# A change to a kernel

A Trainium2 kernel in raw Bass. Each change is traced through the code before it is run; then its result is given, and at the end why.

## The inputs

From the reference program:

~~~python
kernel_name = 'mk_adaln_d1_jaxref_r8_37b329'
~~~

The reference program's inputs, by name, type and shape:

~~~text
L0_attn_x: float32 [8, 512, 128]
L0_attn_Wq: float32 [128, 128]
L0_attn_bq: float32 [128]
L0_attn_Wk: float32 [128, 128]
L0_attn_bk: float32 [128]
L0_attn_Wv: float32 [128, 128]
L0_attn_bv: float32 [128]
L0_attn_Wo: float32 [128, 128]
L0_attn_bo: float32 [128]
L0_attn_gamma: float32 [128]
L0_attn_beta: float32 [128]
L0_ffn_router: float32 [128, 8]
L0_ffn_experts_gate: float32 [8, 128, 64]
L0_ffn_experts_up: float32 [8, 128, 64]
L0_ffn_experts_down: float32 [8, 64, 128]
L0_ffn_shared_gate: float32 [128, 128]
L0_ffn_shared_up: float32 [128, 128]
L0_ffn_shared_down: float32 [128, 128]
L0_c: float32 [8, 128]
L0_wmod: float32 [128, 768]
~~~

## The kernel

This version passes the check below. Parts that the changes do not touch are left out, as marked.

~~~python
from contextlib import ExitStack
import numpy as np
import concourse.bass as bass
from concourse import mybir
F32 = mybir.dt.float32
BF16 = mybir.dt.bfloat16
ALU = mybir.AluOpType
ACT = mybir.ActivationFunctionType
AX_X = mybir.AxisListType.X
P = 128
B = 8
T = 512
TT = T // P
C = 128
H = 16
DH = C // H
GH = 4
G = H // GH
# ... lines 19 to 24 stand in the diff
FB = E * DE // P
MB = FB + 1
VC = 32
EPS = 1e-5
# ... lines 29 to 39 stand in the diff
SELECT_AFTER = (3, 7, 9)
SELECTS = len(SELECT_AFTER)
EXTRA = {
    0: {0: [("mod0", "first"), ("xin", "next")], 2: [("wdb", "prev")], 3: [("uev", "")], 5: [("xs", "next")],
        6: [("xn", "next")], 10: [("o", "")], 18: [("msplit", "cur")], 22: [("xt", "next"), ("mod1", "first")],
        24: [("max", "cur")]},
    1: {0: [("q", "next")], 7: [("k", "next")], 8: [("msplit", "cur")], 9: [("uev", "")], 10: [("xres", "prev")],
        11: [("o", "")], 13: [("ot", "prev")], 14: [("mod2", "first")], 16: [("y", "prev"), ("ystat", "prev")],
        19: [("yn", "prev")], 20: [("mod3", "first")], 21: [("yg", "prev")], 23: [("max", "cur")],
        26: [("x2", "prev"), ("mod4", "first")], 28: [("stack", "next")], 29: [("v", "next")]},
    2: {0: [("centre0", "first")], 2: [("x2stat", "prev")], 3: [("uev", "")], 5: [("x2n", "prev")],
        8: [("x2t", "prev")], 13: [("lg", "prev")], 15: [("route", "prev"), ("g0", "prev")], 18: [("prob", "prev")],
        20: [("msplit", "cur")], 21: [("above", "prev"), ("u0", "prev"), ("rank", "prev")], 23: [("g1", "prev")],
        24: [("o", "")], 26: [("u1", "prev")], 27: [("g2", "prev")],
        28: [("centre1", "first"), ("ct", "prev"), ("u2", "prev")], 29: [("max", "cur")]},
    3: {0: [("uev", "")], 2: [("c0", "prev")], 6: [("g3", "prev")], 9: [("c1", "prev")], 10: [("u3", "prev")],
        15: [("g4", "prev")], 16: [("u4", "prev")], 23: [("c2", "prev")], 25: [("down0", "prev")],
        28: [("c3", "prev"), ("down1", "prev")],
        29: [("max", "cur"), ("msplit", "cur"), ("down2", "prev"), ("down3", "prev"), ("o", ""), ("down4", "prev"), ("fin", "prev")]},
}
LAST = ["y", "ystat", "yn", "yg", "x2", "x2stat", "x2n", "x2t", "lg", "route", "prob", "above", "rank", "g0", "g1",
        "u0", "ct", "g2", "u1", "g3", "u2", "c0", "g4", "u3", "u4", "c1", "down0", "c2", "down1", "down2", "c3",
# ... lines 62 to 71 stand in the diff
            [5, 5, 9, 11, 17, 20, 25, 26, 28, 29]]
LATER = {
    "dve": {(0, "msplit", 0): 4, (0, "o", 0): 6, (0, "s1", 3): -2, (0, "s1", 5): -1, (0, "s1", 6): -1, (1, "k", 0): 2,
        (1, "msplit", 0): 12, (1, "s1", 6): 1, (1, "s1", 8): 1, (1, "s1", 10): 1, (1, "x2", 0): -3, (2, "g", 0): 2,
        (2, "g", 2): 3, (2, "msplit", 0): 8, (2, "s1", 4): -2, (2, "u", 2): 8, (2, "x2stat", 0): -3,
        (3, "fin", 0): 6, (3, "g", 4): -3, (3, "s1", 2): 2, (3, "s1", 7): -3, (3, "s1", 8): 12, (3, "s1", 9): 8,
        (3, "s1", 10): 4, (3, "u", 3): -4, (3, "u", 4): 4},
    "pool": {(0, "s2", 9): 8, (1, "k", 0): 4, (1, "ot", 0): 4, (1, "s2", 7): 4, (2, "s2", 3): 4, (2, "s2", 9): 1,
        (2, "x2stat", 0): 1, (3, "c", 0): -1, (3, "c", 1): 7},
    "act": {(0, "max", 0): 4, (0, "s2", 2): -1, (0, "s2", 3): 1, (0, "s2", 6): 2, (0, "s2", 7): 1, (0, "s2", 9): 9,
        (2, "ct", 0): -2, (2, "x2t", 0): -1, (3, "c", 0): 2, (3, "s2", 6): 1, (3, "s2", 9): 3},
}
def numbered(name):
    return (name[:-1], int(name[-1])) if name[-1].isdigit() and name != "x2" else (name, 0)
def slots(has_prev, has_cur, has_next, engine=None):
    live = {"prev": has_prev, "cur": has_cur, "next": has_next, "first": not has_prev}
    last = not has_cur
    later = LATER.get(engine, {})
    out = []
    def put(s, k, rank, name, a):
        at = STEPS * s + k + later.get((s, name, a), 0)
        out.append((min(at, STEPS * G - 1), rank, len(out), (s, name, a)))
    for s in range(G):
        s1 = has_cur
        s2 = has_cur if s > 0 else has_prev
# ... lines 97 to 113 left out
    if last:
        out += [(G - 1, *numbered(name)) for name in LAST]
    return out
PROLOGUE = [(0, *numbered(name)) for name in (
    "xin", "xs", "cond", "xn", "late", "xt", "q", "spread", "k", "stack", "v", "gates0", "gates1", "gates2", "gates3")]
# ... lines 119 to 129 stand in the diff
        return (before if it == 0 else 0) + misc_uses(it).index(task)
    before += len(misc_uses(0))
    each = len(misc_uses(1))
    if isinstance(it, int) and it >= LOOP[1]:
        before += (LOOP[1] - 1) * each + (len(misc_uses(B - 1)) if it == B else 0)
        return before + misc_uses(it).index(task)
    return it * each + (before - each + misc_uses(1).index(task))
def v_use(b):
    return misc_at(b - 1, (s_of(b - 1, "v"), "v", 0))
# ... lines 139 to 144 stand in the diff
    for m, v in waits:
        need(eng, m, v)
def walk(eng, engine, run):
    for task in PROLOGUE:
        run(-1, *task)
    for task in slots(False, True, True, engine):
        run(0, *task)
    for it in range(*LOOP):
        for task in slots(True, True, True, engine):
            run(it, *task)
    for task in slots(True, True, False, engine):
        run(B - 1, *task)
    for task in slots(True, False, False, engine):
# ... lines 158 to 166 stand in the diff
        def bank(name):
# ... lines 168 to 176 stand in the diff
        wg, wu = sb("wg", [P, MB * P]), sb("wu", [P, MB * P])
        wd = sb("wd", [P, MB, C])
        w_router = sb("w_router", [P, E])
        bq_col, bk_col = sb("bq_col", [P, 1]), sb("bk_col", [P, 1])
        bv_col, bv_rep = sb("bv_col", [P, 1]), sb("bv_rep", [P, P])
        bo_rest, bo_parts = sb("bo_rest", [P, PARTS, C]), sb("bo_parts", [P, T], BF16)
        ones_bf = sb("ones_bf", [P, P], BF16)
        wo_sum, wo_mean, bo_sum, bo_mean = (sb(x, [P, 1]) for x in ("wo_sum", "wo_mean", "bo_sum", "bo_mean"))
        bo_row, gamma_row, beta_row = (sb(x, [P, C]) for x in ("bo_row", "gamma_row", "beta_row"))
        wmod_sb = sb("wmod_sb", [P, 6 * C])
        cond_sb, cond_t, cond_s = (sb(x, [B, P]) for x in ("cond_sb", "cond_t", "cond_s"))
        cond_T = sb("cond_T", [P, B])
# ... lines 189 to 195 stand in the diff
        pick = sb("pick", [P, FB, 2, DE], BF16)
        neg_half = sb("neg_half", [P, TT])
        zero_row = sb("zero_row", [1, 512], BF16)
        x_in, x_n = sb("x_in", [P, TT, C]), sb("x_n", [P, TT, C])
        h1T = sb("h1T", [P, T])
# ... lines 201 to 206 stand in the diff
        probs = [sb(f"probs{i}", [P, GH, P_LEN]) for i in range(2)]
        u_sb = sb("u_sb", [P, T])
        denom = sb("denom", [P, TT * GH])
        o_tok = sb("o_tok", [P, TT, C])
        oT = sb("oT", [P, T])
        x_res, x2, x2_n = (sb(x, [P, TT, C]) for x in ("x_res", "x2", "x2_n"))
# ... lines 213 to 217 left out
        y_sq, square = sb("y_sq", [P, TT]), sb("square", [P, TT, C])
        wd_b = sb("wd_b", [P, MB, C])
        lmax, esum, erec = (sb(x, [P, TT]) for x in ("lmax", "esum", "erec"))
        logit, expo, rank, coef, coef_rest = (
            sb(x, [P, TT, E]) for x in ("logit", "expo", "rank", "coef", "coef_rest"))
        prob = sb("prob", [P, TT, 2 * E])
        above = sb("above", [P, TT, E, E])
        coef_parts = sb("coef_parts", [P, TT, P], BF16)
# ... lines 226 to 231 stand in the diff
        rows_in = sem("rows_in")
        ffn_in = sem("ffn_in")
        cond_in = sem("cond_in")
# ... lines 235 to 237 left out
        ct_step = sem("ct_step")
        cond_mm = sem("cond_mm")
        centred, bias_mm, wd_ready = sem("centred"), sem("bias_mm"), sem("wd_ready")
# ... lines 241 to 248 left out
        misc_written, misc_read = sem("misc_written"), sem("misc_read")
        stacked = [sem(f"stacked{g}") for g in range(G)]
        s1_written, s1_reduced = sem("s1_written"), sem("s1_reduced")
# ... lines 252 to 258 left out
        y_written, y_scaled, y_gamma, x2_ready = (sem(x) for x in ("y_written", "y_scaled", "y_gamma", "x2_ready"))
# ... lines 260 to 262 left out
        weighted = sem("weighted")
        gate_written, tanh_ready, gate_read = sem("gate_written"), sem("tanh_ready"), sem("gate_read")
        up_written, up_read = sem("up_written"), sem("up_read")
# ... lines 266 to 273 stand in the diff
        BO_ROWS = PART_ROW * (PARTS - 1) + 1
        BIAS_STEPS = 6 + 2 * PARTS
        def tok(dram, b):
# ... lines 277 to 281 left out
        def first(it):
            return isinstance(it, int) and it == -1
        def last(it):
            return isinstance(it, int) and it == B
# ... lines 286 to 292 stand in the diff
            return s2_bank[0] if last(it) else gate_bank
        @block.sync
        def _(sp):
            sp.dma_start(x_in[:, :, :], tok(x, 0)).then_inc(x_in_ready, 16)
            sp.dma_start(cond_sb[:, :], cond).then_inc(cond_in, 16)
            sp.dma_start(wmod_sb[:, :], wmod).then_inc(cond_in, 16)
            for dst, src in ((wq, Wq), (wk, Wk), (wv, Wv)):
                sp.dma_start(dst[:, :], src).then_inc(qkv_in, 16)
            sp.dma_start(bq_col[:, :], bq.unsqueeze(1)).then_inc(qkv_in, 16)
            sp.dma_start(bk_col[:, :], bk.unsqueeze(1)).then_inc(qkv_in, 16)
# ... lines 303 to 314 stand in the diff
                    sp.dma_start(x_res[:, :, :], tok(x, it - 1)).then_inc(xres_in, 16)
                if name == "stack":
                    sp.wait_ge(const_done, 1)
                    for g in range(G):
                        need(sp, stacked[g], it * (16 * Q_DMAS) + 16 * Q_DMAS)
# ... lines 320 to 331 stand in the diff
                    if isinstance(it, int) and it < 0:
                        load_stacks(0, 1)
                if name == "load" and s < 2:
# ... lines 335 to 337 left out
                if name == "max":
                    sp.wait_ge(misc_read, misc_at(it, (s, "max", 0)) + 1)
# ... lines 340 to 349 left out
        def _(pool):
# ... lines 351 to 356 left out
            for m in (ident, ident_bf):
                final = nc.gpsimd.affine_select(out=m[:, :], in_=m[:, :], compare_op=ALU.not_equal, fill=1.0,
                                               base=0, pattern=[[-1, P]], channel_multiplier=1)
            final = nc.gpsimd.affine_select(out=causal[:, :], in_=causal[:, :], compare_op=ALU.is_ge, fill=MASKED,
                                           base=0, pattern=[[-1, P]], channel_multiplier=1)
            final.then_inc(const_done, 1)
            def late_constants():
# ... lines 364 to 367 left out
                for va in v_aug:
                    final = nc.gpsimd.memset(va[:, :, :, :], 0.0)
                final.then_inc(const_step, 1)
                pool.wait_ge(const_step, 2)
                for va in v_aug:
                    final = nc.gpsimd.memset(va[:, :, :, DH:DH + 1], 1.0)
# ... lines 374 to 390 left out
            def run(it, s, name, a):
                if name == "xs":
                    inv_std("x", x_mv, x_ve, x_rstd, it + 2)
                if name == "xn" and not first(it):
                    need_all(pool, (const_done, 1), (x_rstd, it + 2))
                    for t in range(TT):
                        final = nc.gpsimd.tensor_scalar(x_n[:, t, :], x_in[:, t, :], mean_var["x"][:, t, 0:1],
# ... lines 398 to 401 left out
                if name == "wdb":
                    need(pool, down_written, it - 1)
                    pool.wait_ge(gates_read, 4)
                    pool.wait_ge(ct_step, 14)
                    pool.wait_ge(ffn_in, 16 * FFN_DMAS)
                    nc.gpsimd.tensor_tensor(wd_b[:, :, :], wd[:, :, :],
                                            gate_b[:, it - 1, :].unsqueeze(1).to_broadcast([P, MB, C]),
# ... lines 409 to 415 stand in the diff
                if name == "k" and not first(it):
                    split_rest(it, (s, "k", 0), k_parts, k_rest, k_second, k_split)
                if name == "s2" and a in SELECT_AFTER:
# ... lines 419 to 423 left out
                    else:
                        at = P_AT[0] if a == SELECT_AFTER[0] else P_AT[2]
# ... lines 426 to 460 left out
        def _(act):
# ... lines 462 to 482 left out
            def run(it, s, name, a):
# ... lines 484 to 502 left out
                if name == "s2":
# ... lines 504 to 507 left out
                    src = s2_bank[u % 2][:, :]
                    if a < 8:
                        at = P_AT[j]
                        dst = pr[:, h, at:at + 512]
                    else:
                        dst = pr[:, h:h + 2, P_AT[2]:P_AT[2] + 256]
                        src = src.rearrange("p (a b) -> p a b", a=2)
# ... lines 515 to 523 left out
                if name == "max":
# ... lines 525 to 527 left out
                    nc.scalar.activation(max_rows[:, :], misc_bf[0:PARTS * GH * TT, 0:P], ACT.Copy).then_inc(misc_read, 1)
                if name == "ot":
                    act.wait_ge(misc_written, misc_at(it, (s, "ot", 0)) + 1)
                    nc.scalar.activation(oT[:, :], misc[:, :], ACT.Copy).then_inc(misc_read, 1)
                if name == "x2t":
                    act.wait_ge(misc_written, misc_at(it, (s, "x2t", 0)) + 1)
                    nc.scalar.activation(h2T[:, :], misc[:, :], ACT.Identity, scale=mod_cols[:, 3, it - 1].unsqueeze(1),
                                         bias=mod_cols[:, 2, it - 1].unsqueeze(1)).then_inc(misc_read, 1)
# ... lines 536 to 548 stand in the diff
                    act.wait_ge(misc_read, misc_at(it, (s_of(it, "lg"), "lg", 0)) + 1)
                    nc.scalar.activation(expo[:, :, :], logit[:, :, :], ACT.Exp).then_inc(expo_ready, 1)
                if name == "ct":
                    act.wait_ge(misc_written, misc_at(it, (s, "ct", 0)) + 1)
                    nc.scalar.activation(coef_T[:, :], misc_bf[:, 0:T], ACT.Copy).then_inc(misc_read, 1)
                if name == "c" and not last(it):
                    act.wait_ge(misc_written, misc_at(it, (s, "c", a)) + 1)
# ... lines 556 to 564 left out
        def _(dve):
            nc.vector.memset(k_stack[64:MROWS, :, :].rearrange("p h t -> p (h t)").bitcast(F32),
                             float(np.array([0xBF80BF80], np.uint32).view(np.float32)[0])).then_inc(minus_ones, 1)
            def condition():
                dve.wait_ge(ct_step, 1)
                nc.vector.scalar_tensor_tensor(cond_s[:, :], cond_t[:, :], 1.0, cond_sb[:, :], ALU.add,
                                               ALU.mult).then_inc(ct_step, 1)
# ... lines 572 to 579 stand in the diff
                nc.vector.tensor_copy(cond_rep[:, :, :], cond_T[:, :].unsqueeze(2).to_broadcast([P, B, P])).then_inc(ct_step, 1)
            def gates(i):
                dve.wait_ge(cond_mm, 3 + i)
                gate, banks = ((gate_a, s1_bank), (gate_b, s2_bank))[i // 2]
                half = B // 2
                nc.vector.tensor_copy(gate[:, half * (i % 2):half * (i % 2 + 1), :],
                                      banks[i % 2][:, 0:half * C].rearrange("p (b c) -> p b c", b=half)).then_inc(gates_read, 1)
            def modulation(i):
                gate, at = (gate_a, gate_b)[i // 2 % 2], 6 + 4 * (i // 2)
# ... lines 589 to 642 left out
            def normalise(key, dst, src, rstd_sem, norm_sem, b1):
                dve.wait_ge(rstd_sem, b1)
                for t in range(TT):
                    final = nc.vector.tensor_scalar(dst[:, t, :], src[:, t, :], mean_var[key][:, t, 0:1],
# ... lines 647 to 661 left out
            def run(it, s, name, a):
# ... lines 663 to 676 left out
                    normalise("x", x_n, x_in, x_rstd, x_norm, 1)
                if name == "q":
                    rest_of(it, name, bq_col, q_parts, q_rest, q_first, q_split)
# ... lines 680 to 694 stand in the diff
                    if g == 0 and not (isinstance(it, int) and it == 0):
                        dve.wait_ge(misc_written, misc_at(it, (s_of(it, "ot"), "ot", 0)) + 1)
                    view = misc[:, :].rearrange("p (c v) -> p c v", v=VC)
                    nc.vector.reciprocal(denom[:, :].unsqueeze(2), view[:, :, DH:DH + 1]).then_inc(denom_ready, 1)
                    dve.wait_ge(denom_ready, it * G + (s - 1))
                    nc.vector.tensor_tensor(
                        o_tok[:, :, GH * DH * g:GH * DH * (g + 1)].rearrange("p t (h d) -> p t h d", h=GH),
                        misc[:, :].rearrange("p (t h v) -> p t h v", t=TT, h=GH)[:, :, :, 0:DH],
                        denom[:, :].rearrange("p (t h) -> p t h", t=TT).unsqueeze(3).to_broadcast([P, TT, GH, DH]),
# ... lines 704 to 715 stand in the diff
                if name == "x2n":
                    normalise("x2", x2_n, x2, x2_rstd, x2_norm, it)
                if name == "route":
                    dve.wait_ge(misc_written, misc_at(it, (s_of(it, "lg"), "lg", 0)) + 1)
                    lg = misc_tok[:, :, 0:E]
                    nc.vector.reduce_max(lmax[:, :], lg, AX_X).then_inc(lmax_ready, 1)
# ... lines 722 to 736 left out
                if name == "above":
# ... lines 738 to 741 left out
                    nc.vector.tensor_tensor(above[:, :, :, :], others, own, ALU.is_gt).then_inc(route_step, 1)
                if name == "rank":
                    r0 = it * ROUTE_STEPS - ROUTE_STEPS
                    dve.wait_ge(route_step, r0 + 5)
                    nc.vector.reduce_sum(rank[:, :, :], above[:, :, :, :], AX_X).then_inc(route_step, 1)
                    dve.wait_ge(route_step, r0 + 6)
                    nc.vector.scalar_tensor_tensor(coef[:, :, :], rank[:, :, :], 1.5, prob[:, :, 0:E], ALU.is_lt,
# ... lines 749 to 765 stand in the diff
                    dve.wait_ge(down_written, it)
                    nc.vector.tensor_tensor(out_sb[:, :, :], down_of(it)[:, :].rearrange("p (t c) -> p t c", t=TT),
                                            x2[:, :, :], ALU.add).then_inc(gate_read, 1)
            walk(dve, "dve", run)
        @block.tensor
        def _(pe):
            def condition():
                pe.wait_ge(const_done, 1)
                pe.wait_ge(ct_step, 2)
# ... lines 775 to 781 stand in the diff
                pe.wait_ge(ct_step, 6)
                half = B // 2
                for b in range(half):
# ... lines 785 to 789 left out
            def take_misc(it, task):
                need(pe, misc_read, misc_at(it, task))
            def transposes(dst, src, idn):
                for t in range(TT):
                    final = nc.tensor.transpose(dst[:, P * t:P * (t + 1)], src(t), idn[:, :])
                return final
            def run(it, s, name, a):
# ... lines 797 to 812 left out
                if name in ("q", "k"):
                    take_misc(it, (s, name, 0))
                    nc.tensor.matmul(misc[:, :], (wq if name == "q" else wk)[:, :], h1T[:, :],
                                     start=True, stop=True).then_inc(misc_written, 1)
                if name == "v":
                    take_misc(it, (s, "v", 0))
                    for t in range(TT):
                        final = nc.tensor.matmul(misc_tok[:, t, :], h1T[:, P * t:P * (t + 1)], wv[:, :],
# ... lines 821 to 842 stand in the diff
                    if a == 0:
                        pe.wait_ge(max_landed, it * (16 * G) + 16 * s)
                    need(pe, exp_done, it * (G * U2) + (u - 1))
                    dst, at = s2_bank[u % 2], 0
                    for h, j in S2_UNITS[a]:
                        w = T - P * j
                        hh = GH * g + h
                        final = nc.tensor.matmul(dst[:, at:at + w], k_stack[0:MROWS, hh, P * j:P * (j + 1)],
# ... lines 851 to 853 left out
                if name == "pv":
# ... lines 855 to 861 left out
                    for h in range(GH):
                        final = nc.tensor.matmul(pv_bank[VC * h:VC * (h + 1), P * j:T], v_aug[(it - (n < 0)) % 2][:, j, GH * g + h, :],
# ... lines 864 to 872 left out
                if name == "o":
                    pe.wait_ge(u_ready, it * G + (s - 1))
                    take_misc(it, (s, "o", 0))
                    transposes(misc, lambda t: u_sb[:, P * t:P * (t + 1)], ident).then_inc(misc_written, 1)
                if name == "ot":
                    take_misc(it, (s, "ot", 0))
                    transposes(misc, lambda t: o_tok[:, t, :], ident).then_inc(misc_written, 1)
# ... lines 880 to 890 stand in the diff
                    pe.wait_ge(x2_norm, it)
                    take_misc(it, (s, "x2t", 0))
                    transposes(misc, lambda t: x2_n[:, t, :], ident).then_inc(misc_written, 1)
                if name == "lg":
                    take_misc(it, (s, "lg", 0))
                    for t in range(TT):
                        final = nc.tensor.matmul(misc_tok[:, t, 0:E], h2T[:, P * t:P * (t + 1)], w_router[:, :],
                                                start=True, stop=True)
                    final.then_inc(misc_written, 1)
                if name == "ct":
                    pe.wait_ge(coef_split, it)
                    take_misc(it, (s, "ct", 0))
                    transposes(misc_bf, lambda t: coef_parts[:, t, :], ident_bf).then_inc(misc_written, 1)
# ... lines 904 to 911 stand in the diff
                        pe.wait_ge(s1_reduced, it * (G * U1))
                    else:
                        pe.wait_ge(gate_read, it * GATE_USES + (max(a - 1, 0) - GATE_USES))
# ... lines 915 to 930 stand in the diff
                                     start=True, stop=True).then_inc(misc_written, 1)
# ... lines 932 to 938 stand in the diff
                            pe.wait_ge(exp_done, it * (G * U2))
                        nc.tensor.matmul(down_of(it)[:, :], zero_row[:, 0:P], zero_row[:, :], start=True, stop=False)
                    elif last(it):
                        pe.wait_ge(misc_read, misc_at(it, (s, "c", a - 1)) + 1)
# ... lines 943 to 968 left out
~~~

## The check

Each version is built for the chip and then run in the instruction-level simulator with its race detector on. The run must end, and the outputs must be finite and agree with the reference within bounds. A version can fail by a data race, a semaphore race, a deadlock, NaN or inf, wrong values, a read of memory that it has not written, or a refusal by the build. The simulator fills memory that was never written with NaN and refuses most reads of bytes that still belong to an earlier tile.

## Change 1, to the kernel above

~~~diff
--- before.py
+++ after.py
@@ -19,6 +19,9 @@
 PARTS = 3
 KROWS = PARTS * PARTS * DH
 MROWS = KROWS + PARTS
+HALF = P // 2
+K_SLOTS = 2 * PARTS - 1
+ROTATIONS = (1, 2, 0)
 SROWS = PARTS * DH
 E = 8
 DE = 64
@@ -29,11 +32,10 @@
 SCALE = DH ** -0.5
 NEXT_UP = 1.1 * 2.0 ** -24
 MASKED = -3.0e38
-S1_UNITS = ([(h, 1, 3) for h in range(GH)] + [(h, 1, 2) for h in range(GH)]
-            + [(0, 2, 1), (2, 2, 1)] + [(0, 4, 0)])
+S1_PAIRS = [((0,), 3), ((2,), 3), ((0,), 2), ((2,), 2), ((0, 2), 1), ((0, 2), 0)]
 S2_UNITS = ([[(h, 0)] for h in range(GH)] + [[(h, 3), (h, 1)] for h in range(GH)]
             + [[(0, 2), (1, 2)], [(2, 2), (3, 2)]])
-U1, U2 = len(S1_UNITS), len(S2_UNITS)
+U1, U2 = 2 * len(S1_PAIRS), len(S2_UNITS)
 P_AT = {0: 0, 3: 512, 1: 640, 2: 1024}
 P_LEN = 1280
 PV_ORDER = [(0, 1), (1, 2), (3, 2), (2, 3)]
@@ -62,10 +64,10 @@
         "down3", "down4", "fin"]
 PV_STEPS = [[23, 0, 2, 4], [26, 2, 8, 8], [27, 0, 3, 3], [29, 0, 1, 1]]
 STEPS = 30
-S1_STEPS = [[0, 0, 7, 10, 12, 13, 14, 16, 16, 17, 21],
-            [0, 0, 2, 5, 8, 10, 12, 13, 17, 19, 19],
-            [0, 0, 2, 6, 8, 10, 12, 16, 19, 24, 27],
-            [0, 0, 2, 4, 6, 8, 10, 17, 19, 25, 27]]
+S1_STEPS = [[0, 7, 12, 14, 16, 21],
+            [0, 2, 8, 12, 17, 19],
+            [0, 2, 8, 12, 19, 27],
+            [0, 2, 6, 10, 19, 27]]
 S2_STEPS = [[1, 9, 10, 12, 14, 14, 16, 17, 21, 22],
             [5, 6, 12, 15, 16, 17, 17, 19, 20, 24],
             [1, 1, 2, 5, 9, 11, 18, 23, 24, 26],
@@ -119,11 +121,11 @@
 KINDS = {-1: PROLOGUE, 0: slots(False, True, True), **{b: slots(True, True, True) for b in range(1, B - 1)},
          B - 1: slots(True, True, False), B: slots(True, False, False)}
 LOOP = (1, B - 1)
-MISC_TASKS = ("o", "ot", "x2t", "lg", "ct", "c", "xt", "q", "k", "v", "max")
+MISC_TASKS = ("o", "ot", "u", "x2t", "lg", "ct", "c", "xt", "q", "k", "v", "max")
 def misc_uses(kind):
-    return [x for x in KINDS[kind] if x[1] in MISC_TASKS]
-def s_of(it, task):
-    return next(s for s, name, _ in KINDS[it if isinstance(it, int) else 1] if name == task)
+    return [x for x in KINDS[kind] if x[1] in MISC_TASKS and (kind, x[1]) != (B, "u")]
+def s_of(it, task, a=0):
+    return next(s for s, name, i in KINDS[it] if (name, i) == (task, a))
 def misc_at(it, task):
     before = len(misc_uses(-1))
     if isinstance(it, int) and it <= 0:
@@ -139,6 +141,11 @@
 def need(eng, sem, value):
     if not isinstance(value, int) or value > 0:
         eng.wait_ge(sem, value)
+def hidden_made(eng, it, a, up_read, misc_read):
+    if it == B:
+        eng.wait_ge(up_read, a + 1)
+    elif it > 0:
+        eng.wait_ge(misc_read, misc_at(it, (s_of(it, "u", a), "u", a)) + 1)
 def need_all(eng, const, *waits):
     waits = [(m, v if isinstance(v, int) else eng.to_reg(v)) for m, v in waits]
     eng.wait_ge(*const)
@@ -158,9 +165,8 @@
         run(B, *task)
 def block_kernel(nc, x, Wq, bq, Wk, bk, Wv, bv, Wo, bo, gamma, beta, router, w_gate, w_up, w_down,
                  sh_gate, sh_up, sh_down, cond, wmod, out):
-    q_scr = nc.dram_tensor("q_scr", [P, PARTS, T], BF16, kind="Internal").ap()
-    k_scr = [nc.dram_tensor(f"k_scr{r}", [P, PARTS, T], BF16, kind="Internal").ap()
-             for r in range(PARTS)]
+    q_scr = nc.dram_tensor("q_scr", [H, PARTS * DH, T], BF16, kind="Internal").ap()
+    k_scr = nc.dram_tensor("k_scr", [H, K_SLOTS * DH, T], BF16, kind="Internal").ap()
     with ExitStack() as ctx:
         def sb(name, shape, dt=F32):
             return ctx.enter_context(nc.sbuf_tensor(name, shape, dt))
@@ -168,9 +174,9 @@
             return ctx.enter_context(nc.psum_tensor(name, [P, 512], F32))
         def sem(name):
             return ctx.enter_context(nc.semaphore(name))
-        s1_bank = [bank("s1_bank0"), bank("s1_bank1")]
+        s1_bank = [bank(f"s1_bank{i}") for i in range(3)]
         s2_bank = [bank("s2_bank0"), bank("s2_bank1")]
-        pv_bank, misc, gate_bank, up_bank = (bank(x) for x in ("pv_bank", "misc", "gate_bank", "up_bank"))
+        pv_bank, misc, gate_bank = (bank(x) for x in ("pv_bank", "misc", "gate_bank"))
         misc_tok = misc[:, :].rearrange("p (t c) -> p t c", t=TT)
         misc_bf = misc[:, :].bitcast(BF16)
         wq, wk, wv, wo = (sb(x, [P, C]) for x in ("wq", "wk", "wv", "wo"))
@@ -189,7 +195,6 @@
         cond_rep = sb("cond_rep", [P, B, P])
         mod_cols = sb("mod_cols", [P, 4, B])
         gate_a, gate_b = sb("gate_a", [P, B, C]), sb("gate_b", [P, B, C])
-        gate_sign, gate_abs = sb("gate_sign", [P, B, C]), sb("gate_abs", [P, B, C])
         gamma_a, beta_a = sb("gamma_a", [P, B, C]), sb("beta_a", [P, B, C])
         ident, ident_bf = sb("ident", [P, P]), sb("ident_bf", [P, P], BF16)
         causal = sb("causal", [P, P], BF16)
@@ -201,6 +206,7 @@
         q_parts, k_parts = sb("q_parts", [P, PARTS, T], BF16), sb("k_parts", [P, PARTS, T], BF16)
         q_rest, k_rest = sb("q_rest", [P, T]), sb("k_rest", [P, T])
         q_stack, k_stack = sb("q_stack", [P, H, T], BF16), sb("k_stack", [P, H, T], BF16)
+        q_odd, k_odd = sb("q_odd", [P, H // 2, T], BF16), sb("k_odd", [P, H // 2, T], BF16)
         v_aug = [sb(f"v_aug{i}", [P, TT, H, VC]) for i in range(2)]
         row_max = [sb(f"row_max{i}", [P, PARTS, GH, TT]) for i in range(2)]
         max_rows = sb("max_rows", [PARTS * GH * TT, P], BF16)
@@ -226,6 +232,9 @@
         coef_T = sb("coef_T", [P, T], BF16)
         tanh_sb, silu_sb = sb("tanh_sb", [P, T]), sb("silu_sb", [P, T])
         hidden = sb("hidden", [P, MB, T])
+        gate_sign, gate_abs = (
+            hidden[:, :, :].rearrange("p m t -> p (m t)")[:, B * C * i:B * C * (i + 1)].rearrange("p (b c) -> p b c", c=C)
+            for i in range(2))
         coef_sb = sb("coef_sb", [P, T])
         out_sb = sb("out_sb", [P, TT, C])
         qkv_in = sem("qkv_in")
@@ -266,8 +275,8 @@
         down_written, stored = sem("down_written"), sem("stored")
         block = ctx.enter_context(nc.Block())
         QKV_DMAS, ROW_DMAS, FFN_DMAS = 5, 4, 11
-        Q_DMAS = 2 * PARTS
-        SCR_DMAS = 1 + 1 + 2 * (PARTS - 1)
+        Q_DMAS = 4 * PARTS
+        SCR_DMAS = PARTS + K_SLOTS
         GATE_USES = MB + 1
         ROUTE_STEPS = 6
         PART_ROW = 32
@@ -286,7 +295,7 @@
         def gate_of(it, a):
             return s1_bank[0] if last(it) and a % 2 else gate_bank
         def up_of(it, a):
-            return s1_bank[1] if last(it) and a % 2 else up_bank
+            return s1_bank[1 + a % 2] if last(it) else misc
         def silu_of(it, a):
             return coef_sb if last(it) and a % 2 else silu_sb
         def down_of(it):
@@ -303,12 +312,17 @@
             def load_stacks(it, g, written=scr_written):
                 need(sp, s2_written, it * (G * U2) + U2 * (g + 1 - G))
                 need(sp, written, it * (16 * SCR_DMAS) + 16 * SCR_DMAS)
-                heads = slice(GH * g, GH * g + GH)
-                for r in range(PARTS):
-                    rows = slice(SROWS * r, SROWS * (r + 1))
-                    for stack, scr in ((q_stack, q_scr), (k_stack, k_scr[r])):
-                        src = scr.rearrange("(h d) s t -> (d s) h t", d=DH)
-                        sp.dma_start(stack[rows, heads, :], src[:, heads, :]).then_inc(stacked[g], 16)
+                heads, pair = slice(GH * g, GH * g + GH), slice(GH // 2 * g, GH // 2 * g + GH // 2)
+                for i, r in enumerate(ROTATIONS):
+                    rows = slice(SROWS * i, SROWS * (i + 1))
+                    odd_parts = min(PARTS, HALF // DH - PARTS * i)
+                    odd_rows = slice(HALF + SROWS * i, HALF + SROWS * i + DH * odd_parts)
+                    for stack, odd, scr, at in ((q_stack, q_odd, q_scr, 0), (k_stack, k_odd, k_scr, DH * r)):
+                        sp.dma_start(stack[rows, heads, :],
+                                     scr[heads, at:at + SROWS, :].rearrange("h r t -> r h t")).then_inc(stacked[g], 16)
+                        sp.dma_start(odd[odd_rows, pair, :],
+                                     scr[GH * g + 1:GH * g + GH:2, at:at + DH * odd_parts, :]
+                                     .rearrange("h r t -> r h t")).then_inc(stacked[g], 16)
             def run(it, s, name, a):
                 if name == "xres":
                     need(sp, x2_ready, it - 1)
@@ -320,12 +334,12 @@
                     for rows, done in (((slice(0, P // G), first_written), (slice(P // G, P), scr_written))
                                        if first(it) else ((slice(0, P), scr_written),)):
                         sp.wait_ge(q_split, it + 2)
-                        sp.dma_start(q_scr[rows], q_parts[rows]).then_inc(done, 16)
+                        at = slice(rows.start // DH, rows.stop // DH)
+                        for i in range(PARTS):
+                            sp.dma_start(q_scr[at, DH * i:DH * (i + 1), :], q_parts[rows, i, :]).then_inc(done, 16)
                         sp.wait_ge(k_split, it + 2)
-                        sp.dma_start(k_scr[0][rows], k_parts[rows]).then_inc(done, 16)
-                        for r in range(1, PARTS):
-                            sp.dma_start(k_scr[r][rows, 0:PARTS - r, :], k_parts[rows, r:PARTS, :]).then_inc(done, 16)
-                            sp.dma_start(k_scr[r][rows, PARTS - r:PARTS, :], k_parts[rows, 0:r, :]).then_inc(done, 16)
+                        for i in range(K_SLOTS):
+                            sp.dma_start(k_scr[at, DH * i:DH * (i + 1), :], k_parts[rows, i % PARTS, :]).then_inc(done, 16)
                         if done is first_written:
                             sp.wait_ge(minus_ones, 1)
                             load_stacks(0, 0, first_written)
@@ -409,7 +423,7 @@
                                             ALU.mult).then_inc(wd_ready, 1)
                 if name == "c" and not last(it):
                     pool.wait_ge(misc_read, misc_at(it, (s, "c", a)) + 1)
-                    pool.wait_ge(up_read, it * MB + (a + 1 - MB))
+                    hidden_made(pool, it, a, up_read, misc_read)
                     nc.gpsimd.tensor_tensor(hidden[:, a, :], hidden[:, a, :], coef_sb[:, :], ALU.mult).then_inc(weighted, 1)
                 if name == "q" and not first(it):
                     split_rest(it, (s, "q", 0), q_parts, q_rest, q_second, q_split)
@@ -536,13 +550,13 @@
                 if name == "ystat":
                     act.wait_ge(y_written, it)
                     for t in range(TT):
-                        final = nc.scalar.activation(square[:, t, :], up_bank[:, P * t:P * (t + 1)], ACT.Square,
+                        final = nc.scalar.activation(square[:, t, :], gate_bank[:, P * t:P * (t + 1)], ACT.Square,
                                                      accum_out=y_sq[:, t:t + 1])
                     final.then_inc(y_squares, 1)
                 if name == "yn":
                     act.wait_ge(y_rstd, it)
                     for t in range(TT):
-                        y = up_bank[:, P * t:P * (t + 1)]
+                        y = gate_bank[:, P * t:P * (t + 1)]
                         final = nc.scalar.activation(y, y, ACT.Copy, scale=rstd["y"][:, t:t + 1])
                     final.then_inc(y_scaled, 1)
                 if name == "route":
@@ -572,8 +586,8 @@
                 dve.wait_ge(cond_mm, 1)
                 nc.vector.tensor_scalar(cond_T[:, :], pv_bank[:, 0:B], 0.5, None, ALU.mult).then_inc(ct_step, 1)
                 dve.wait_ge(cond_mm, 2)
-                nc.vector.tensor_copy(mod_cols[:, 0::2, :], up_bank[:, 0:2 * B].rearrange("p (j b) -> p j b", j=2)).then_inc(ct_step, 1)
-                nc.vector.tensor_scalar(mod_cols[:, 1::2, :], up_bank[:, 2 * B:4 * B].rearrange("p (j b) -> p j b", j=2),
+                nc.vector.tensor_copy(mod_cols[:, 0::2, :], gate_bank[:, 0:2 * B].rearrange("p (j b) -> p j b", j=2)).then_inc(ct_step, 1)
+                nc.vector.tensor_scalar(mod_cols[:, 1::2, :], gate_bank[:, 2 * B:4 * B].rearrange("p (j b) -> p j b", j=2),
                                         1.0, None, ALU.add).then_inc(ct_step, 1)
             def spread():
                 dve.wait_ge(ct_step, 5)
@@ -680,15 +694,17 @@
                 if name == "k":
                     rest_of(it, name, bk_col, k_parts, k_rest, k_first, k_split)
                 if name == "s1":
-                    u = U1 * s + a
-                    h, nh, qt = S1_UNITS[a]
-                    dve.wait_ge(s1_written, it * (G * U1) + (u + 1))
+                    heads, qt = S1_PAIRS[a]
+                    w, nh = P * (qt + 1), len(heads)
                     if a == 0:
                         need(dve, max_landed, it * (16 * G) + 16 * (s - 1))
-                    w = P * (qt + 1)
-                    nc.vector.reduce_max(row_max[s % 2][:, 0, h:h + nh, qt],
-                                         s1_bank[u % 2][:, 0:nh * w].rearrange("p (h k) -> p h k", h=nh),
-                                         AX_X).then_inc(s1_reduced, 1)
+                    for odd in range(2):
+                        u = U1 * s + 2 * a + odd
+                        h = heads[0] + odd
+                        dve.wait_ge(s1_written, it * (G * U1) + (u + 1))
+                        nc.vector.reduce_max(row_max[s % 2][:, 0, h:h + 2 * nh - 1:2, qt],
+                                             s1_bank[u % 3][:, 0:nh * w].rearrange("p (h k) -> p h k", h=nh),
+                                             AX_X).then_inc(s1_reduced, 1)
                 if name == "o":
                     g = (s - 2) % G
                     dve.wait_ge(misc_written, misc_at(it, (s, "o", 0)) + 1)
@@ -704,12 +720,12 @@
                         ALU.mult).then_inc(misc_read, 1)
                 if name == "yg":
                     dve.wait_ge(y_scaled, it)
-                    y = up_bank[:, :].rearrange("p (t c) -> p t c", t=TT)
+                    y = gate_bank[:, :].rearrange("p (t c) -> p t c", t=TT)
                     nc.vector.tensor_tensor(y, y, over_tiles(gamma_a[:, it - 1, :]), ALU.mult).then_inc(y_gamma, 1)
                 if name == "x2":
                     dve.wait_ge(y_gamma, it)
                     dve.wait_ge(xres_ready, it)
-                    nc.vector.tensor_tensor(x2[:, :, :], up_bank[:, :].rearrange("p (t c) -> p t c", t=TT), x_res[:, :, :], ALU.add).then_inc(x2_ready, 1)
+                    nc.vector.tensor_tensor(x2[:, :, :], gate_bank[:, :].rearrange("p (t c) -> p t c", t=TT), x_res[:, :, :], ALU.add).then_inc(x2_ready, 1)
                 if name == "x2stat":
                     dve.wait_ge(x2_ready, it)
                     layer_stats("x2", x2, x2_stats, x2_mv, it)
@@ -749,17 +765,28 @@
                                                    ALU.mult).then_inc(coef_ready, 1)
                 if name == "g":
                     dve.wait_ge(tanh_ready, it * MB + (a + 1 - MB))
-                    need(dve, up_read, it * MB + ((max(a - 1, 0) if last(it) else a) - MB))
+                    if last(it):
+                        if a > 1:
+                            hidden_made(dve, it, a - 2, up_read, misc_read)
+                        elif a == 0:
+                            hidden_made(dve, it - 1, MB - 1, up_read, misc_read)
+                    elif a > 0:
+                        hidden_made(dve, it, a - 1, up_read, misc_read)
+                    else:
+                        hidden_made(dve, it - 1, MB - 1, up_read, misc_read)
                     nc.vector.scalar_tensor_tensor(silu_of(it, a)[:, :], tanh_sb[:, :], 1.0, gate_of(it, a)[:, :], ALU.add,
                                                    ALU.mult).then_inc(gate_read, 1)
                 if name == "u":
-                    dve.wait_ge(up_written, it * MB + (a + 1 - MB))
+                    if last(it):
+                        dve.wait_ge(up_written, a + 1)
+                    else:
+                        dve.wait_ge(misc_written, misc_at(it, (s, "u", a)) + 1)
                     dve.wait_ge(gate_read, it * GATE_USES + (a + 1 - GATE_USES))
                     nc.vector.scalar_tensor_tensor(hidden[:, a, :], silu_of(it, a)[:, :], 0.5, up_of(it, a)[:, :], ALU.mult,
-                                                   ALU.mult).then_inc(up_read, 1)
+                                                   ALU.mult).then_inc(up_read if last(it) else misc_read, 1)
                 if name == "c" and last(it):
                     dve.wait_ge(misc_written, misc_at(it, (s, "c", a)) + 1)
-                    dve.wait_ge(up_read, it * MB + (a + 1 - MB))
+                    hidden_made(dve, it, a, up_read, misc_read)
                     nc.vector.tensor_tensor(hidden[:, a, :], hidden[:, a, :], misc[:, :], ALU.mult).then_inc(misc_read, 1)
                 if name == "fin":
                     need(dve, stored, it * 16 - 16)
@@ -775,7 +802,7 @@
                 nc.tensor.transpose(pv_bank[:, 0:B], cond_s[:, :], ident[0:B, 0:B]).then_inc(cond_mm, 1)
                 pe.wait_ge(ct_step, 3)
                 for i, j in enumerate((0, 3, 1, 4)):
-                    final = nc.tensor.matmul(up_bank[:, B * i:B * (i + 1)], wmod_sb[:, C * j:C * (j + 1)], cond_T[:, :],
+                    final = nc.tensor.matmul(gate_bank[:, B * i:B * (i + 1)], wmod_sb[:, C * j:C * (j + 1)], cond_T[:, :],
                                             start=True, stop=True)
                 final.then_inc(cond_mm, 1)
             def gates(i):
@@ -821,22 +848,27 @@
                                                 start=True, stop=True)
                     final.then_inc(misc_written, 1)
                 if name == "s1":
-                    u = U1 * s + a
-                    h0, nh, qt = S1_UNITS[a]
+                    u = U1 * s + 2 * a
+                    heads, qt = S1_PAIRS[a]
                     if a == 0:
-                        if isinstance(it, int) and it == 0 and s == 0:
+                        if it == 0 and s == 0:
                             pe.wait_ge(gates_read, 4)
                         pe.wait_ge(stacked[s], it * (16 * Q_DMAS) + 16 * Q_DMAS)
                     need(pe, s1_reduced, it * (G * U1) + (u - 1))
                     w = P * (qt + 1)
-                    dst = s1_bank[u % 2]
-                    for i in range(nh):
-                        h = GH * s + h0 + i
-                        nc.tensor.matmul(dst[:, w * i:w * (i + 1)], q_stack[0:KROWS, h, P * qt:P * (qt + 1)],
-                                         k_stack[0:KROWS, h, 0:w], start=True, stop=False)
-                        final = nc.tensor.matmul(dst[:, w * (i + 1) - P:w * (i + 1)], ident_bf[:, :], causal[:, :],
-                                                start=False, stop=True)
-                    final.then_inc(s1_written, 1)
+                    even, odd = s1_bank[u % 3], s1_bank[(u + 1) % 3]
+                    for i, h in enumerate(heads):
+                        hh = GH * s + h
+                        cols, queries = slice(w * i, w * (i + 1)), slice(P * qt, P * (qt + 1))
+                        nc.tensor.matmul(even[:, cols], q_stack[0:HALF, hh, queries], k_stack[0:HALF, hh, 0:w],
+                                         start=True, stop=False)
+                        nc.tensor.matmul(odd[:, cols], q_odd[HALF:P, hh // 2, queries], k_odd[HALF:P, hh // 2, 0:w],
+                                         start=True, stop=False)
+                        for dst in (even, odd):
+                            final = nc.tensor.matmul(dst[:, w * (i + 1) - P:w * (i + 1)], ident_bf[:, :], causal[:, :],
+                                                    start=False, stop=True)
+                            if i == len(heads) - 1:
+                                final.then_inc(s1_written, 1)
                 if name == "s2":
                     u = U2 * (s - 1) + a
                     g = (s - 1) % G
@@ -880,11 +912,11 @@
                 if name == "y":
                     if it == 1:
                         pe.wait_ge(centred, BIAS_STEPS)
-                    need(pe, up_read, it * MB - MB)
-                    nc.tensor.matmul(up_bank[:, :], ones_bf[0:BO_ROWS, :], bo_parts[0:BO_ROWS, :], start=True, stop=False)
+                    need(pe, gate_read, it * GATE_USES - GATE_USES)
+                    nc.tensor.matmul(gate_bank[:, :], ones_bf[0:BO_ROWS, :], bo_parts[0:BO_ROWS, :], start=True, stop=False)
                     pe.wait_ge(misc_read, misc_at(it, (s_of(it, "ot"), "ot", 0)) + 1)
                     for t in range(TT):
-                        final = nc.tensor.matmul(up_bank[:, P * t:P * (t + 1)], oT[:, P * t:P * (t + 1)], wo[:, :],
+                        final = nc.tensor.matmul(gate_bank[:, P * t:P * (t + 1)], oT[:, P * t:P * (t + 1)], wo[:, :],
                                                 start=False, stop=(t == TT - 1))
                     final.then_inc(y_written, 1)
                 if name == "x2t":
@@ -904,8 +936,8 @@
                 if name == "g":
                     if a == 0:
                         pe.wait_ge(misc_read, misc_at(it, (s_of(it, "x2t"), "x2t", 0)) + 1)
-                    if a == 0 and it == 1:
-                        pe.wait_ge(centred, BIAS_STEPS)
+                    if a == 0:
+                        pe.wait_ge(x2_ready, it)
                     if not last(it):
                         need(pe, gate_read, it * GATE_USES + (a - GATE_USES))
                     elif a == 1:
@@ -915,16 +947,14 @@
                     nc.tensor.matmul(gate_of(it, a)[:, :], wg[:, P * a:P * (a + 1)], h2T[:, :], start=True,
                                      stop=True).then_inc(gate_written, 1)
                 if name == "u":
-                    if a == 0:
-                        pe.wait_ge(x2_ready, it)
                     if not last(it):
-                        need(pe, up_read, it * MB + (a - MB))
-                    elif a == 1:
+                        take_misc(it, (s, "u", a))
+                    elif a < 2:
                         pe.wait_ge(s1_reduced, it * (G * U1))
                     else:
-                        pe.wait_ge(up_read, it * MB + (max(a - 1, 0) - MB))
+                        hidden_made(pe, it, a - 2, up_read, misc_read)
                     nc.tensor.matmul(up_of(it, a)[:, :], wu[:, P * a:P * (a + 1)], h2T[:, :], start=True,
-                                     stop=True).then_inc(up_written, 1)
+                                     stop=True).then_inc(up_written if last(it) else misc_written, 1)
                 if name == "c":
                     take_misc(it, (s, "c", a))
                     nc.tensor.matmul(misc[:, :], pick[:, a, :, :].rearrange("p a b -> p (a b)"), coef_T[:, :],
@@ -932,7 +962,7 @@
                 if name == "down":
                     m = (a + FB) % MB
                     if a == 0:
-                        pe.wait_ge(up_read, it * MB)
+                        hidden_made(pe, it, MB - 1, up_read, misc_read)
                         pe.wait_ge(gate_read, it * GATE_USES - 1)
                         pe.wait_ge(wd_ready, it)
                         if last(it):
~~~

### Trace

1. The hunks, in diff order.
- Constants: `HALF` 64, `K_SLOTS` 5, `ROTATIONS`; `S1_PAIRS` (6 entries) replaces `S1_UNITS`, so `U1` = 12.
- `S1_STEPS`: 6 steps per group. The `LATER` table has no hunk.
- `MISC_TASKS` gains "u"; `misc_uses` drops it for kind B; `s_of` takes `a`; new helper `hidden_made`.
- `q_scr`, `k_scr` reshaped to head-major DRAM.
- Banks: a third `s1_bank`, no `up_bank`.
- SBUF: `q_odd`, `k_odd` added; `gate_sign`, `gate_abs` become views of `hidden`.
- `Q_DMAS` 12, `SCR_DMAS` 8; `up_of` returns `misc`, or `s1_bank[1 + a % 2]` in the tail.
- SP: stack loads and scratch stores rewritten.
- Pool, ACT, DVE: `hidden_made` waits; y moves to `gate_bank`; s1 reductions by pairs.
- PE: s1 in two row halves; y, g, u, down waits changed; u counted on `misc_written`/`misc_read`.

2. Do the DMA counts agree? `load_stacks` issues 3 rotations × 2 tensors × 2 copies = 12 = `Q_DMAS`. The scratch stores issue 3 for q and 5 for k = 8 = `SCR_DMAS`, once on `first_written` and once on `scr_written` in the prologue. Both agree.

3. Do the stacked rows pair correctly? Rotation i loads q parts 0,1,2 at rows 24i and k slots r..r+2, where slot n holds part n % 3. Rotation order 1, 2, 0 gives all nine products in 72 rows. `HALF` keeps 64 rows: the last rotation loses its third part, which is q part 2 with k part 2, the smallest term, and only for the row maximum. For odd heads `odd_parts` is 3, 3, min(3, 8−6) = 2, so the rows run 64..88, 88..112, 112..128, exactly filling `HALF:P`. s2 still contracts `0:MROWS`. The minus ones at rows 72..74 stay untouched, and `minus_ones` is awaited before group 0 loads over rows 64..71. This holds.

4. s1 banks: 12 units per group, 48 per iteration, a multiple of 3, so `u % 3` is continuous. A pair at u writes banks last used by units u−3 and u−2; `need(pe, s1_reduced, ... (u - 1))` means units through u−2 are reduced. Within a pair, even heads contract at row 0 and odd heads at row 64, into different banks, and across pairs the `s1_reduced` wait orders each reuse of a bank, so the PSUM page's warning about different row tiles in one bank is met. The widest unit is 512 columns, one bank. `row_max[..., h:h + 2 * nh - 1:2, qt]` selects h, or h and h+2, correct. Banks total 3+2+3 = 8.

5. SBUF: `q_odd` and `k_odd` add 8 KiB each per partition, and the gate views remove 8 KiB; net +8 KiB, and the total cannot be formed from the printed lines. The views need 2·8·128·4 = 8 KiB of `hidden`'s 5·512·4 = 10 KiB, so they fit.

6. y in `gate_bank`: the PE waits for all of the previous iteration's `gate_read`, and g a=0 now waits `x2_ready` ≥ it, which follows the last read of y. That order closes.

7. The u task now shares `misc`. The PE writes misc users in `KINDS` order, each after all earlier users are read: `need(pe, misc_read, misc_at(it, task))`. Does the DVE reach each u early enough for the PE to go on? The DVE order comes from `slots(..., engine)` with `LATER["dve"]`, still holding `(2, "u", 2): 8`. That delay was harmless when u2 was written to `up_bank`.

8. Positions, with at = 30·s + k + later. `EXTRA[2][28]` ends with `("u2", "prev")`, so on the PE u2 is at 60+28 = 88. `EXTRA[2][29]` has `("max", "cur")`: PE position 89. `S1_STEPS[3][0]` = 0, so s1 (3,0) is at 90 for both engines (no `LATER` entry for it). On the DVE u2 is at 88+8 = 96. DVE s1 (3,0) at 90 and s1 (3,1) at 92 both precede it. `put` applies the shift by key, and `numbered("u2")` gives ("u", 2), so the key matches; the loop in `slots` that calls `put` is left out, but keys such as `(2, "g", 2)` exist only for that purpose.

9. Trip it = 0: "prev" is not live, so no u2 exists and nothing blocks. Trip it = 1, a middle trip it = 4, and it = 7 all contain both "prev" and "cur". At it = 1:
- PE at 88 writes u2 into `misc` and increments `misc_written`.
- PE at 89 is max of group 2, the next entry of `misc_uses`; to own `misc` it must have `misc_read` ≥ `misc_at(1, (2, "max", 0))`, a count that includes the read of u2.
- The only increment for u2 is the DVE's `.then_inc(up_read if last(it) else misc_read, 1)`, at DVE position 96.
- DVE at 90 is `dve.wait_ge(s1_written, it * (G * U1) + (u + 1))` with u = 36: value 48+37 = 85.
- The 85th increment comes from the PE's s1 (3,0), at 90, behind max at 89.

10. Can anything break this ring? The PE body of max is in a left-out stretch. ACT reads `misc_bf` for max and increments `misc_read`, SP awaits that count, and `misc_at` numbers max among the users, so the PE must take the bank there like every printed misc writer. ACT's max cannot stand in for the missing count, since it needs the PE's max write. The DVE queue is in order, so a blocked s1 (3,0) holds u2 behind it. Both start conditions of DVE s1 (3,0) were checked: its `max_landed` need is for 16·2, the maxima of groups 0 and 1, which have landed and do not matter. The ring is PE max → DVE u2 → DVE s1 (3,0) → PE s1 (3,0) → PE max.

11. A second place: `(3, "u", 3): -4` moves DVE u3 from 100 to 96, before DVE s1 (3,2) at 96+2 = 98. PE u3 and PE s1 (3,3) are both at 100, and s1 (3,3) needs `s1_reduced` through unit 40, which DVE s1 (3,2) supplies after u3. Whether this also locks depends on ranks that are left out. `(3, "u", 4): 4` gives DVE 110; the PE's next misc user c2 is at 113, with the DVE s1 (3,4) at 109 and PE s1 (3,4) at 109 after u4 at 106, so u4 alone does not block there.

12. The tail it = B uses `up_read` counted from 0. The PE takes `s1_bank[1]`/`[2]` after all of s1 is reduced, and a ≥ 2 waits for hidden a−2. It closes, but is never reached.

13. Weighing: the stacked rows, bank rotation and y move hold. The in-order ring of step 9 depends on no timing and appears in the first iteration with a previous batch. The remaining doubt is the unseen PE body of max. The forecast is that PE and DVE wait on each other for ever in iteration 1.

Verdict before the run: it deadlocks (chance of passing: 6 in 100).

### Result

The version deadlocked.

~~~text
DeadlockException: Deadlock detected!
simulate(): machine quiescent with 9 timeline(s) still parked — deadlock:
  Core 0: PE waits for ACT, ACT waits for PE.
  Core 0: PE is stuck at I-5404 (Matmult, kernel.py:902): misc_read (Sem129) is 29 and must be >= 30. ACT I-1890 (Activation, kernel.py:542) would add 1, but comes 1 instruction after I-1889, where ACT is stuck; 165 more instructions would add to it.
  Core 0: ACT is stuck at I-1889 (EventSemaphore, just before kernel.py:542): misc_written (Sem128) is 30 and must be >= 31. PE I-5404 (Matmult, kernel.py:902) would add 1, but PE is stuck at it; 164 more instructions would add to it.
  Core 0: SP is stuck at I-248 (DMACopy, kernel.py:354): misc_read (Sem129) is 29 and must be >= 31. ACT I-1890 (Activation, kernel.py:542) would add 1, but comes 1 instruction after I-1889, where ACT is stuck; 165 more instructions would add to it.
  Core 0: PL is stuck at I-927 (EventSemaphore, just before kernel.py:427): misc_read (Sem129) is 29 and must be >= 32. ACT I-1890 (Activation, kernel.py:542) would add 1, but comes 1 instruction after I-1889, where ACT is stuck; 165 more instructions would add to it.
  Core 0: DVE is stuck at I-3318 (TensorReduce, kernel.py:705): s1_written (Sem134) is 84 and must be >= 85. PE I-5409 (Matmult, kernel.py:868) would add 1, but comes 4 instructions after I-5404, wh
~~~

## Trying a fix

Step 9's ring: misc_read 29 against 30 is the missing read of u2, and s1_written 84 against 85 is the DVE at unit 36 ahead of it. The repair must put g2 and u2 before position 90; step 11's u3 shift gets the same cure.

~~~diff
--- before.py
+++ after.py
@@ -76,7 +76,7 @@
     "dve": {(0, "msplit", 0): 4, (0, "o", 0): 6, (0, "s1", 3): -2, (0, "s1", 5): -1, (0, "s1", 6): -1, (1, "k", 0): 2,
         (1, "msplit", 0): 12, (1, "s1", 6): 1, (1, "s1", 8): 1, (1, "s1", 10): 1, (1, "x2", 0): -3, (2, "g", 0): 2,
-        (2, "g", 2): 3, (2, "msplit", 0): 8, (2, "s1", 4): -2, (2, "u", 2): 8, (2, "x2stat", 0): -3,
+        (2, "g", 2): 2, (2, "msplit", 0): 8, (2, "s1", 4): -2, (2, "u", 2): 1, (2, "x2stat", 0): -3,
         (3, "fin", 0): 6, (3, "g", 4): -3, (3, "s1", 2): 2, (3, "s1", 7): -3, (3, "s1", 8): 12, (3, "s1", 9): 8,
-        (3, "s1", 10): 4, (3, "u", 3): -4, (3, "u", 4): 4},
+        (3, "s1", 10): 4, (3, "u", 4): 4},
     "pool": {(0, "s2", 9): 8, (1, "k", 0): 4, (1, "ot", 0): 4, (1, "s2", 7): 4, (2, "s2", 3): 4, (2, "s2", 9): 1,
         (2, "x2stat", 0): 1, (3, "c", 0): -1, (3, "c", 1): 7},
~~~

On the DVE, g2 and u2 now stand at 89, after msplit and before s1 (3,0) at 90, so max can take misc. Without its shift u3 stands at 100, after s1 (3,2) at 98. No count or space changes. The order of g2 before u2 at 89 likely follows insertion, as u2, g3 and u3 had at 96. The tail and hidden's gate views remain unproved; passing is likely. Chance of passing: 80 in 100.

The patched version passed the check.

The pass confirms that reading u2 on the DVE ahead of s1 (3,0) cures the ring; the patched version was not run on a chip. "must put g2 and u2 before position 90" is too strong: placing PE u2 after s1 (3,0) would also avoid this ring. The order of g2 before u2 at 89 rests on ranks that are not printed; since DVE u2 waits for the `gate_read` of g2, a run that ends bears that order out. The u3 edit, untested alone, is not proven needed. The patch gives up u2's later DVE slot. `LATER` keeps dead s1 keys above index 5, such as `(1, "s1", 6)`.

## Why change 1 failed

The deciding rule comes from the code's waits plus in-order queues: the PE may take `misc` only after every earlier use is read, and a delayed DVE read cannot pass a wait in front of it. In the earlier kernel, u2 was written to `up_bank`, so the PE's max did not wait for its late read. The Trainium skill's page "TensorE: Matmul & The Clock Gate" gives VectorE strict FIFO and MATMULs in program order, so a chip would hang too (not run).

The trace in hindsight. Steps 8 to 10 decided it, and they hold. Step 10 inferred the wait in the left-out PE max body; the parked PE matmul settles it. Step 8 inferred how the left-out loop calls `put`, and the result fits that.

Step 11's doubt about u3 is not settled: the failing run stops earlier, the tie at 100 depends on unprinted ranks, and the patched version removes the shift. Step 12's reading of the tail, not reached in the failing run, is borne out by the patched version, which ran to its end.

To carry over. When a task is moved onto a bank shared in a fixed order, compare each engine's own position for its read with the next user of that bank. Check per-engine delays tuned for the old bank, and look for a wait placed before the delayed read that needs work queued behind that next user.
